# Starting the expert layer's first GELUs early and sharing the gate-logit evacuation between two engines

A Trainium2 kernel in raw Bass, reviewed for correctness before it was run.

## The reference

~~~python
import numpy as np
import jax
import jax.numpy as jnp
def _softmax(x, axis=-1):
    return jax.nn.softmax(x, axis=axis)
def _gelu(x):
    return jax.nn.gelu(x, approximate=True)
def _silu(x):
    return jax.nn.silu(x)
def _sigmoid(x):
    return jax.nn.sigmoid(x)
def _layernorm(x, axis=-1, eps=1e-05):
    m = jnp.mean(x, axis=axis, keepdims=True)
    v = jnp.var(x, axis=axis, keepdims=True)
    return (x - m) / jnp.sqrt(v + eps)
def _scatter_add(tgt, idx, src, axis=0):
    return tgt.at[idx].add(src)
def _segment_sum(src, seg, n):
    return jax.ops.segment_sum(src, seg, n)
kernel_name = 'mk_gps_d1_gnn_r32_0899ed'
def setup_inputs(seed: int=0):
    np.random.seed(seed)
    _w = jnp.asarray
    def _rec_inputs():
        import jax
        import jax.numpy as jnp
        _gk = jax.random.key(seed)
        x = -8.776e-05 + 1 * jax.random.normal(jax.random.fold_in(_gk, 1), (625, 256), jnp.float32)
        src = jax.random.randint(jax.random.fold_in(_gk, 2), (20000,), 0, 625, jnp.int32)
        dst = jax.random.randint(jax.random.fold_in(_gk, 3), (20000,), 0, 625, jnp.int32)
        _o = jnp.argsort(dst, stable=True)
        src = src[_o]
        dst = dst[_o]
        return (x, src, dst)
    x, src, dst = _rec_inputs()
    def _L0_gnn_setup():
        import jax, jax.numpy as jnp
        import numpy as np
        N_NODES = 625
        key = jax.random.key(seed)
        k1, k2, k3, k4 = jax.random.split(key, 4)
        d = 256
        E = 10000
        x = jax.random.normal(k1, (N_NODES, d), dtype=jnp.float32)
        edge_index = jax.random.randint(k2, (2, E), 0, N_NODES, dtype=jnp.int64)
        limit = float(np.sqrt(6.0 / (d + d)))
        W_l = jax.random.uniform(k3, (d, d), dtype=jnp.float32, minval=-limit, maxval=limit)
        W_r = jax.random.uniform(k4, (d, d), dtype=jnp.float32, minval=-limit, maxval=limit)
        b_r = jnp.zeros((d,), dtype=jnp.float32)
        return {'x': x, 'edge_index': edge_index, 'W_l': W_l, 'W_r': W_r, 'b_r': b_r}
    _L0_gnn_all = _L0_gnn_setup()
    _L0_gnn_in = {k: v for k, v in _L0_gnn_all.items() if k in ('W_l', 'W_r', 'b_r')}
    del _L0_gnn_all
    def _L0_mix_setup():
        import jax, jax.numpy as jnp
        import numpy as np
        A, Bc, Cc = (0.5, 1.0, 1.0)
        H = 8
        EPS = 1e-12
        def _normalize(t):
            n = jnp.linalg.norm(t, axis=-1, keepdims=True)
            return t / jnp.maximum(n, EPS)
        key = jax.random.key(seed)
        ks = jax.random.split(key, 5)
        B, N, C = (8, 64, 256)
        D = C // H
        x = jax.random.normal(ks[0], (B, N, C), dtype=jnp.float32)
        Wqkv = jax.random.normal(ks[1], (3 * H * D, C), dtype=jnp.float32) * 0.02
        bqkv = jnp.zeros((3 * H * D,), dtype=jnp.float32)
        Wproj = jax.random.normal(ks[2], (C, H * D), dtype=jnp.float32) * 0.02
        bproj = jnp.zeros((C,), dtype=jnp.float32)
        temperature = jnp.ones((1, H, 1, 1), dtype=jnp.float32)
        return {'x': x, 'Wqkv': Wqkv, 'bqkv': bqkv, 'Wproj': Wproj, 'bproj': bproj, 'temperature': temperature}
    _L0_mix_all = _L0_mix_setup()
    _L0_mix_in = {k: v for k, v in _L0_mix_all.items() if k in ('Wqkv', 'bqkv', 'Wproj', 'bproj', 'temperature')}
    del _L0_mix_all
    def _L0_ffn_setup():
        import jax, jax.numpy as jnp
        import numpy as np
        C = 256
        HID = 1024
        E = 8
        TEMP = 1.0
        key = jax.random.key(seed)
        ks = jax.random.split(key, 7)
        x = jax.random.normal(ks[0], (8, 512, C), dtype=jnp.float32)
        W1 = jax.random.normal(ks[1], (C, HID), dtype=jnp.float32) * 0.02
        b1 = jnp.zeros((HID,), dtype=jnp.float32)
        Wg = jax.random.normal(ks[2], (HID, E), dtype=jnp.float32) * 0.02
        bg = jnp.zeros((E,), dtype=jnp.float32)
        Wd = jax.random.normal(ks[3], (E, HID, C), dtype=jnp.float32) * 0.02
        bd = jnp.zeros((E, C), dtype=jnp.float32)
        return {'x': x, 'W1': W1, 'b1': b1, 'Wg': Wg, 'bg': bg, 'Wd': Wd, 'bd': bd}
    _L0_ffn_all = _L0_ffn_setup()
    _L0_ffn_in = {k: v for k, v in _L0_ffn_all.items() if k in ('W1', 'b1', 'Wg', 'bg', 'Wd', 'bd')}
    del _L0_ffn_all
    return {'x': x, 'src': src, 'dst': dst, 'L0_gnn_W_l': _L0_gnn_in['W_l'], 'L0_gnn_W_r': _L0_gnn_in['W_r'], 'L0_gnn_b_r': _L0_gnn_in['b_r'], 'L0_mix_Wqkv': _L0_mix_in['Wqkv'], 'L0_mix_bqkv': _L0_mix_in['bqkv'], 'L0_mix_Wproj': _L0_mix_in['Wproj'], 'L0_mix_bproj': _L0_mix_in['bproj'], 'L0_mix_temperature': _L0_mix_in['temperature'], 'L0_ffn_W1': _L0_ffn_in['W1'], 'L0_ffn_b1': _L0_ffn_in['b1'], 'L0_ffn_Wg': _L0_ffn_in['Wg'], 'L0_ffn_bg': _L0_ffn_in['bg'], 'L0_ffn_Wd': _L0_ffn_in['Wd'], 'L0_ffn_bd': _L0_ffn_in['bd']}
def reference(x, src, dst, L0_gnn_W_l, L0_gnn_W_r, L0_gnn_b_r, L0_mix_Wqkv, L0_mix_bqkv, L0_mix_Wproj, L0_mix_bproj, L0_mix_temperature, L0_ffn_W1, L0_ffn_b1, L0_ffn_Wg, L0_ffn_bg, L0_ffn_Wd, L0_ffn_bd):
    import jax
    import jax.numpy as jnp
    def _L0_gnn_ref(x, edge_index, W_l, W_r, b_r):
        import jax, jax.numpy as jnp
        import numpy as np
        N_NODES = 625
        src, dst = (edge_index[0], edge_index[1])
        messages = x[src]
        sums = jax.ops.segment_sum(messages, dst, num_segments=N_NODES)
        counts = jax.ops.segment_sum(jnp.ones_like(dst, dtype=x.dtype), dst, num_segments=N_NODES)
        aggr = sums / jnp.maximum(counts, 1.0)[:, None]
        out = aggr @ W_l.T + x @ W_r.T + b_r
        return out
    def _L0_mix_ref(x, Wqkv, bqkv, Wproj, bproj, temperature):
        import jax, jax.numpy as jnp
        import numpy as np
        A, Bc, Cc = (0.5, 1.0, 1.0)
        H = 8
        EPS = 1e-12
        def _normalize(t):
            n = jnp.linalg.norm(t, axis=-1, keepdims=True)
            return t / jnp.maximum(n, EPS)
        B, N, C = x.shape
        D = C // H
        scale = float(D) ** 0.25
        qkv = (x @ Wqkv.T + bqkv).reshape(B, N, 3, H, D)
        qkv = jnp.transpose(qkv, (2, 0, 3, 1, 4))
        q, k, v = (qkv[0], qkv[1], qkv[2])
        q = q * scale
        v1 = jnp.concatenate([jnp.ones((B, H, N, 1), dtype=v.dtype), v], axis=-1)
        qn = _normalize(q) * (scale * temperature)
        kn = _normalize(k) * scale
        vN = v1 / N
        kv_mod = jnp.einsum('bhni,bhnj,bhne->bhije', kn, kn, vN)
        kv = jnp.einsum('bhnd,bhne->bhde', kn, vN)
        vsum = jnp.sum(vN, axis=-2)[:, :, None, :]
        y = A * jnp.einsum('bhni,bhnj,bhije->bhne', qn, qn, kv_mod) + scale ** 2 * Bc * jnp.einsum('bhnd,bhde->bhne', qn, kv) + scale ** 4 * Cc * vsum
        y_norm, y = (y[..., :1], y[..., 1:])
        y = y / y_norm
        out = jnp.transpose(y, (0, 2, 1, 3)).reshape(B, N, H * D)
        return out @ Wproj.T + bproj
    def _L0_ffn_ref(x, W1, b1, Wg, bg, Wd, bd):
        import jax, jax.numpy as jnp
        import numpy as np
        C = 256
        HID = 1024
        E = 8
        TEMP = 1.0
        orig_shape = x.shape
        xf = x.reshape(-1, orig_shape[-1])
        H = jax.nn.gelu(xf @ W1 + b1, approximate=False)
        probs = jax.nn.softmax((H @ Wg + bg) / TEMP, axis=-1)
        assign = jnp.argmax(probs, axis=-1)
        out = jnp.zeros_like(xf)
        for e in range(Wd.shape[0]):
            y = H @ Wd[e] + bd[e]
            sel = (assign == e)[:, None]
            out = out + jnp.where(sel, probs[:, e:e + 1] * y, 0.0)
        return out.reshape(orig_shape)
    edge_index = jnp.stack([src, dst])
    xn = _layernorm(x, axis=-1)
    x = x + _L0_gnn_ref(xn, edge_index, L0_gnn_W_l, L0_gnn_W_r, L0_gnn_b_r) + _L0_mix_ref(xn[None], L0_mix_Wqkv, L0_mix_bqkv, L0_mix_Wproj, L0_mix_bproj, L0_mix_temperature)[0]
    x = x + _L0_ffn_ref(_layernorm(x, axis=-1)[None], L0_ffn_W1, L0_ffn_b1, L0_ffn_Wg, L0_ffn_bg, L0_ffn_Wd, L0_ffn_bd)[0]
    return x
_drawn_inputs = setup_inputs
def setup_inputs(seed=0):
    import zlib
    import numpy as np
    out = dict(_drawn_inputs(seed))
    spreads = {'L0_gnn_b_r': (0.0, 0.1),
     'L0_mix_bqkv': (0.0, 0.384),
     'L0_mix_bproj': (0.0, 0.1),
     'L0_mix_temperature': (1.0, 0.6),
     'L0_ffn_b1': (0.0, 0.793),
     'L0_ffn_bg': (0.0, 0.542),
     'L0_ffn_bd': (0.0, 0.8)}
    factors = {'L0_mix_Wqkv': 8.0,
     'L0_mix_Wproj': 2.706,
     'L0_ffn_W1': 3.789,
     'L0_ffn_Wg': 4.095,
     'L0_ffn_Wd': 4.634}
    for name, (base, spread) in spreads.items():
        noise = np.random.default_rng([zlib.crc32(name.encode()), seed]).standard_normal(out[name].shape)
        drawn = base * np.exp(spread * noise) if base else spread * noise
        out[name] = jnp.asarray(drawn.astype(out[name].dtype))
    for name, factor in factors.items():
        out[name] = (out[name] * factor).astype(out[name].dtype)
    return out
~~~

## The kernel before

This version passed the check below.

Parts that the change does not touch are left out, as marked.

~~~python
from contextlib import ExitStack
import concourse.bass as bass
from concourse import mybir
F32 = mybir.dt.float32
F16 = mybir.dt.float16
BF16 = mybir.dt.bfloat16
I32 = mybir.dt.int32
U32 = mybir.dt.uint32
ALU = mybir.AluOpType
ACT = mybir.ActivationFunctionType
AX = mybir.AxisListType
P = 128
LN_EPS = 1e-5
NORM_EPS = 1e-12
def gps_layer(nc, x, edges, w_qkv, b_qk, b_v, w_lr, b_r, w_proj, b_proj, temp,
              w1, b1, wg, bg, wd, bd, rows_sorted, out):
    N, C = out.shape
    TP = 125
    T = N // TP
    KC = C // P
    NCH = edges.shape[2]
    GC = 5
    NG = NCH // GC
    OHB = 7
    OHW = TP * (T - 1) + P
    H = temp.shape[1]
    D = C // H
    HG = P // D
    SC2 = float(D) ** 0.5
    SC = SC2 ** 0.5
    HID = w1.shape[2]
    KH = HID // P
    E = bg.shape[0]
    HALF = [(0, (N + 1) // 2), ((N + 1) // 2, N)]
    HW = HALF[0][1]
    BANK = 512
    SPLIT = [(0, BANK), (BANK, N)]
    EB = 4
    EVEN = 112
    assert EB <= T
    assert N == T * TP and NG * GC == NCH and H == 2 * HG
    with ExitStack() as ctx:
        def sb(name, shape, dt=F32):
            return ctx.enter_context(nc.sbuf_tensor(name, shape, dt))
        def sem(name):
            return ctx.enter_context(nc.semaphore(name))
        ps = ctx.enter_context(nc.psum_tensor("ps", [P, 8, BANK], F32))
# ... lines 48 to 67 left out
        WD = E * KH * C
        OH = OHB * 2 * GC * OHW // 2
        BIG = 2 * KH * N
# ... lines 71 to 98 left out
        QB = P + 1
# ... lines 100 to 109 left out
        RW = C + rows_sorted.shape[1]
        row = sb("row", [TP, T, RW])
        RK = rows_sorted.shape[1]
# ... lines 113 to 129 left out
        MA = sb("MA", [P, 2, P])
# ... lines 131 to 135 left out
        NGB = 4
# ... lines 137 to 140 left out
        PW = N + N % 2
        lgT = yT_sb[:, 0:N]
        perm = at_sb[0:TP, 0:T * PW // 2].bitcast(BF16).rearrange("p (t n) -> p t n", t=T)
        xs = qk_sb[0:TP, 0:3 * T * C // 2].bitcast(BF16).rearrange("p (i t c) -> p i t c", i=3, t=T)
        A = at_sb[0:TP, :].rearrange("p (t n) -> p t n", t=T)
        AT = big[0:TP, 0:T * N].rearrange("p (s n) -> p s n", s=T)
# ... lines 147 to 164 left out
        STEPS = T + E - 1
# ... lines 166 to 179 left out
        in_w1 = sem("in_w1")
        in_gate = sem("in_gate")
        in_wd = sem("in_wd")
        in_bd = sem("in_bd")
        zeros_ready = sem("zeros_ready")
        ids_ready = sem("ids_ready")
        ident_ready = sem("ident_ready")
        ranks_ready = sem("ranks_ready")
        consts_ready = sem("consts_ready")
        node_ready = sem("node_ready")
        pool_chain = sem("pool_chain")
        dve_chain = sem("dve_chain")
        flag_rows = sem("flag_rows")
        flag_sum = sem("flag_sum")
        flags_ready = sem("flags_ready")
        oh_ready = sem("oh_ready")
        steps_ready = sem("steps_ready")
        wg_zero = sem("wg_zero")
        AT_ps = sem("AT_ps")
        AT_copied_a = sem("AT_copied_a")
        AT_copied_v = sem("AT_copied_v")
        lgT_ps = sem("lgT_ps")
        lgT_copied = sem("lgT_copied")
        sq_ready = sem("sq_ready")
        var2_ready = sem("var2_ready")
        std2_ready = sem("std2_ready")
        xn2_ready = sem("xn2_ready")
        x2T_ps = sem("x2T_ps")
        x2T_ready = sem("x2T_ready")
        xs_ready = sem("xs_ready")
        perm_ready = sem("perm_ready")
        oh_free = sem("oh_free")
        var_ready = sem("var_ready")
        std_ready = sem("std_ready")
        xn_ready = sem("xn_ready")
        scales_ready = sem("scales_ready")
        A_done = sem("A_done")
        A_copied_a = sem("A_copied_a")
        A_copied_v = sem("A_copied_v")
        A_ready = sem("A_ready")
        b7_full = sem("b7_full")
        b7_free = sem("b7_free")
        half_ready = sem("half_ready")
        sums_ready = sem("sums_ready")
# ... lines 224 to 249 left out
        x2_ready = sem("x2_ready")
        f_ps = sem("f_ps")
        h_ready = sem("h_ready")
        lg_ps = sem("lg_ps")
# ... lines 254 to 266 left out
        AW = TP + 1
        TW = (T - 1) * TP
        def a_last(t):
            return ps[:, 5 + t // 4, P * (t % 4):P * (t % 4) + AW]
        def sum_parts():
            for t in range(T):
# ... lines 273 to 275 left out
        def at_block(s, t):
            return ps[0:TP, s, TP * t:TP * (t + 1)] if t < 4 else ps[0:TP, 5 + s // 4, TP * (s % 4):TP * (s % 4 + 1)]
        def at_parts():
            for s in range(T):
                yield AT[:, s, 0:TW], ps[0:TP, s, 0:TW]
            yield AT[:, 0:4, TW:N], ps[0:TP, 5, 0:TW].rearrange("p (s n) -> p s n", n=TP)
            yield AT[:, 4, TW:N], ps[0:TP, 6, 0:TP]
        def act_steps(g):
            return 3
        QKV_BANKS = (7, 4, 5, 6)
        JOB_M = 0
        JOB_QKT = JOB_M + 1
        JOB_U = JOB_QKT + T
        JOB_N = JOB_U + 4
        JOBS = JOB_N + 4
        FIRST = 3
        halves = [(hg, hf) for hg in range(2) for hf in range(2)]
        def groups_past(job):
            return [g for g in (OHB + 2 * job, OHB + 2 * job + 1) if g < NG]
        def x_bank(j):
            return ps[:, 4 + j, :]
        def x2T_bank(t):
            return ps[:, (4, 5, 6, 3, 4)[t], 0:KC * TP].rearrange("p (c n) -> p c n", c=KC)
        RP_BANKS = ((0, 7), (2, 1))
        LGT_PARTS = ((0, 2 * TP), (2 * TP, N))
        ACT_AT = (0, 1, 2, 4)
        EARLY_SPLIT = ((0, TW), (TW, N))
        def f_at(again, k):
            return 2 * BANK * ((k + 1 - again) % 2)
        FIRST_PARTS = ((0, KH // 2), (KH // 2, KH - 1), (KH - 1, KH))
        units = [(hg, hf, m, pr) for hg in range(2) for hf in range(2) for m in range(T) for pr in range(2)]
        SLOTS = 3
        block = ctx.enter_context(nc.Block())
        @block.sync
        def _(sp):
            sp.dma_start(edges_sb[:, :, :], edges).then_inc(in_e, 16)
            sp.wait_ge(in_x, 16)
            sp.dma_start(wqkv_sb[:, :, :], w_qkv).then_inc(in_wqkv, 16)
            sp.dma_start(bqk_all[:, :], b_qk.partition_broadcast(P)).then_inc(in_bqk, 16)
            sp.dma_start(wlr_sb[:, :, :], w_lr).then_inc(in_wlr, 16)
            sp.dma_start(br_all[:, :], b_r.partition_broadcast(P)).then_inc(in_bias, 16)
            sp.dma_start(bproj_all[:, :], b_proj.partition_broadcast(P)).then_inc(in_bias, 16)
            sp.dma_start(temp_all[:, :], temp.partition_broadcast(P)).then_inc(in_bias, 16)
            sp.dma_start(bv_sb[:, :], b_v).then_inc(in_bv, 16)
            sp.dma_start(wproj_sb[:, :, :], w_proj).then_inc(in_wproj, 16)
            sp.dma_start(w1_sb[:, :, :], w1).then_inc(in_w1, 16)
            sp.dma_start(b1_sb[:, :], b1).then_inc(in_gate, 16)
            sp.wait_ge(wg_zero, 1)
            sp.dma_start(wg_sb[:, :, 0:E], wg).then_inc(in_gate, 16)
            sp.dma_start(bg_col[0:E, :], bg).then_inc(in_gate, 16)
            sp.wait_ge(A_ready, T + 1)
            for e in range(E):
# ... lines 328 to 335 left out
        def _(pool):
# ... lines 337 to 373 left out
            pool.wait_ge(flag_read, 1)
            step(nc.gpsimd.tensor_tensor(edge_tiles[:, :, 0:2], edge_tiles[:, :, 0:2], edge_tiles[:, :, 2:4], ALU.add))
            step(nc.gpsimd.tensor_tensor(edge_tiles[:, :, 0], edge_tiles[:, :, 0], edge_tiles[:, :, 1], ALU.add))
            first, last = edge_tiles[:, 0, 0], edge_tiles[:, 1, 0]
            step(nc.gpsimd.tensor_tensor(span[:, :], last, first, ALU.subtract))
            step(nc.gpsimd.tensor_scalar(two_code[:, :], span[:, :], 0.0, 8.0, ALU.is_gt, ALU.mult))
            step(nc.gpsimd.tensor_scalar(more_code[:, :], span[:, :], 1.0, 128.0, ALU.is_gt, ALU.mult))
            step(nc.gpsimd.tensor_tensor(two_code[:, :], two_code[:, :], last, ALU.mult))
            step(nc.gpsimd.tensor_tensor(more_code[:, :], more_code[:, :], first, ALU.add))
            step(nc.gpsimd.tensor_tensor(two_code[:, :], two_code[:, :], more_code[:, :], ALU.add))
            step(nc.gpsimd.tensor_tensor(between[:, :, :], tile_of[:, :, :], first[:, None, :].broadcast_to([1, T, NG]),
                                         ALU.subtract))
# ... lines 386 to 393 left out
            pool.wait_ge(in_bias, 48)
            step(nc.gpsimd.tensor_tensor(br_sb[:, :], br_sb[:, :], bproj_sb[:, :], ALU.add))
            for t in range(T):
                ins = nc.gpsimd.tensor_tensor(xb[:, t, :], x_sb[:, t, :], br_sb[:, :], ALU.add)
# ... lines 398 to 411 left out
        def _(act):
            act.dma_start(x_all[:, :, :], x).then_inc(in_x, 16)
            act.wait_ge(root_ready, 1)
            nc.scalar.activation(root[:, :], root[:, :], ACT.Sqrt)
            def step_rows(g, first, last):
                for j in range(first, last):
                    ins = nc.scalar.activation(oh[:, g % OHB, 0, j, :], ids_m1[:, :], ACT.Sign,
                                               bias=half_src[:, g * GC + j:g * GC + j + 1])
                return ins
            def fill(g):
                if g >= OHB:
                    act.wait_ge(oh_free, g - OHB + 1)
                step_rows(g, 0, act_steps(g)).then_inc(steps_ready, 1)
            def fill_past(job):
                for g in groups_past(job):
                    fill(g)
            def square(t):
                act.wait_ge(qk_ready, t + 1)
                nc.scalar.activation(sq[:, t, :].rearrange("p (b c) -> p b c", b=4), qk[:, t, :, 0:P], ACT.Square
                                     ).then_inc(sq_ready, 1)
            act.wait_ge(ids_ready, 1)
            act.wait_ge(half_ready, 1)
            step_rows(0, 0, 2)
            act.wait_ge(var_ready, 1)
            nc.scalar.activation(rstd[:, :], rstd[:, :], ACT.Sqrt).then_inc(std_ready, 1)
            step_rows(0, 2, act_steps(0)).then_inc(steps_ready, 1)
            for j in range(3):
                own = slice(2 * TP * j, min(2 * TP * (j + 1), N))
                act.wait_ge(xT_ps, j + 1)
                nc.scalar.copy(xnT[:, :, own], x_bank(j)[:, 0:KC * (own.stop - own.start)].rearrange(
                    "p (c n) -> p c n", c=KC)).then_inc(xT_copied, 1)
# ... lines 443 to 445 left out
            for t in range(T):
                act.wait_ge(qkv_ps, T + t + 1)
                nc.scalar.copy(vz[:, t, 0:2 * C], ps[0:TP, QKV_BANKS[(T + t) % 4], :]).then_inc(vz_ready, 1)
                if t == 0:
                    act.wait_ge(sums_ready, 1)
                    nc.scalar.activation(nrm[:, :, 0, :], nrm[:, :, 0, :], ACT.Sqrt, scale=SC2)
                    nc.scalar.activation(nrm[:, :, 1, :], nrm[:, :, 1, :], ACT.Sqrt).then_inc(std_ready, 1)
            fill(T + 1)
            fill_past(JOB_M)
            for j in range(T):
                act.wait_ge(b7_full, JOB_QKT + j + 1)
                nc.scalar.copy(qkT[:, 4 * TP * j:4 * TP * (j + 1)], ps[:, 7, 0:4 * TP]).then_inc(b7_free, 1)
                fill_past(JOB_QKT + j)
            for j in range(4):
                fill_past(JOB_U + j)
            act.wait_ge(consts_ready, 1)
            for j, (hg, hf) in enumerate(halves):
                lo, hi = HALF[hf]
                act.wait_ge(b7_full, JOB_N + j + 1)
                nc.scalar.activation(rn[:, hg, lo:hi], ps[:, 7, 0:hi - lo], ACT.Identity, bias=base_col[:, :]
                                     ).then_inc(b7_free, 1)
                fill_past(JOB_N + j)
            act.wait_ge(A_done, 1)
            for n, (sums, banks) in enumerate(sum_parts()):
                if n % 2 == 0:
                    nc.scalar.copy(sums, banks).then_inc(A_copied_a, 1)
            for u, (hg, hf, m, pr) in enumerate(units):
                lo, hi = HALF[hf]
                w = hi - lo
                act.wait_ge(s_ps, u // 2 + 1)
                if u >= NGB:
                    act.wait_ge(g_used, (u - NGB) // 2 + 1)
                b = 2 * (u % SLOTS)
                nc.scalar.activation(gsq[:, u % NGB, :, 0:w], ps[0:TP, b:b + 2, 0:w], ACT.Square,
                                     bias=sc2_col[0:TP, :]).then_inc(g_ready, 1)
            for n, (counts, blocks) in enumerate(at_parts()):
                if n in ACT_AT:
                    act.wait_ge(AT_ps, min(n + 1, T))
                    nc.scalar.copy(counts, blocks).then_inc(AT_copied_a, 1)
            def root_of(t):
                act.wait_ge(var2_ready, t + 1)
                nc.scalar.activation(rstd[:, t:t + 1], rstd[:, t:t + 1], ACT.Sqrt).then_inc(std2_ready, 1)
            def x2T_copy(t):
                act.wait_ge(x2T_ps, t + 1)
                nc.scalar.copy(x2nT[:, :, TP * t:TP * (t + 1)], x2T_bank(t)).then_inc(x2T_ready, 1)
            root_of(0)
            root_of(1)
            for t in range(2, T):
                x2T_copy(t - 2)
                root_of(t)
            x2T_copy(T - 2)
            x2T_copy(T - 1)
            act.wait_ge(in_gate, 48)
            def hidden(again):
                for k in range(KH):
                    act.wait_ge(f_ps, again * KH + k + 1)
                    at = f_at(again, k)
                    if not again and k < 2:
                        for n, (lo, hi) in enumerate(EARLY_SPLIT):
                            ins = nc.scalar.activation(hT[:, k, lo:hi], psf[:, at + BANK * n:at + BANK * n + hi - lo],
                                                       ACT.Gelu, bias=b1_sb[:, k:k + 1])
                    else:
                        ins = nc.scalar.activation(hT[:, k, :], psf[:, at:at + N], ACT.Gelu, bias=b1_sb[:, k:k + 1])
                    ins.then_inc(h_ready, 1)
            hidden(0)
            act.wait_ge(ex_in, 1)
            nc.scalar.activation(ex[:, :, :], lg[:, :, :], ACT.Exp).then_inc(ex_ready, 1)
            for c in range(KC):
                act.wait_ge(xsT_ps, c + 1)
                nc.scalar.copy(x2nT[:, c, :], psf[:, 1024 * c:1024 * c + N]).then_inc(xsT_ready, 1)
            hidden(1)
            act.wait_ge(stair_ready, 1)
            act.wait_ge(h_ready, 2 * KH)
            for n in range(EB, STEPS):
                first = act.value_load(stair[0:1, 1, n:n + 1], max_val=(T - 1) * TP)
                act.wait_ge(e_ps, n - EB + 1)
                nc.scalar.copy(hT_step[:, n % EB, :, :], hT[:, :, bass.ds(first, TP)]).then_inc(hT_staged, 1)
        @block.vector
        def _(dve):
            made = [0]
            def step(ins):
                made[0] += 1
                ins.then_inc(dve_chain, 1)
                dve.wait_ge(dve_chain, made[0])
            nc.vector.memset(root[:, :], 1.0).then_inc(root_ready, 1)
            step(nc.vector.memset(sc2_col[:, :], SC2))
            step(nc.vector.memset(bg_col[:, :], 0.0))
            nc.vector.memset(wg_sb[:, :, :], 0.0).then_inc(wg_zero, 1)
            dve.wait_ge(in_e, 16)
            nc.vector.tensor_copy(src_f[:, :], src_i[:, :])
            step(nc.vector.tensor_copy(dst_f[:, :], dst_i[:, :]))
            nc.vector.tensor_scalar(half_src[:, :], src_f[:, :], -1.0, 0.5, ALU.mult, ALU.add).then_inc(half_ready, 1)
            dve.wait_ge(in_x, 16)
            for t in range(T):
# ... lines 540 to 543 left out
            step(ins)
            nc.vector.tensor_scalar(rstd[:, :], mv[:, :, 1], LN_EPS, None, ALU.add).then_inc(var_ready, 1)
            for k in range(1, T):
                ins = nc.vector.tensor_scalar(ge[:, k - 1].rearrange("p g j -> p (g j)"), dst_f[:, :], float(TP * k), None,
# ... lines 548 to 569 left out
            def biased(t):
                dve.wait_ge(qkv_ps, t + 1)
                nc.vector.tensor_tensor(qk[:, t, :, 0:P], ps[0:TP, QKV_BANKS[t % 4], :].rearrange("p (b c) -> p b c", b=4),
                                        bqk_sb[:, :].rearrange("p (b c) -> p b c", b=4), ALU.add).then_inc(qk_ready, 1)
            def head_sums(t):
                dve.wait_ge(sq_ready, t + 1)
                return nc.vector.tensor_reduce(nrm[:, t].rearrange("p w h -> p (w h)"),
                                               sq[:, t, :].rearrange("p (h d) -> p h d", d=D), AX.X, ALU.add)
            fill(0)
            dve.wait_ge(in_bqk, 16)
# ... lines 580 to 618 left out
            for j in range(T):
                fill_past(JOB_QKT + j)
            for j, (hg, hf) in enumerate(halves):
                lo, hi = HALF[hf]
                dve.wait_ge(b7_full, JOB_U + j + 1)
                nc.vector.scalar_tensor_tensor(uq[:, hg, lo:hi], ps[:, 7, 0:hi - lo], ks[:, hg:hg + 1],
                                               qT[:, hg, lo:hi], ALU.add, ALU.mult).then_inc(b7_free, 1)
                fill_past(JOB_U + j)
            for j in range(4):
                fill_past(JOB_N + j)
            dve.wait_ge(A_done, 1)
            for n, (sums, banks) in enumerate(sum_parts()):
                if n % 2:
                    nc.vector.tensor_copy(sums, banks).then_inc(A_copied_v, 1)
# ... lines 633 to 648 left out
            for k in range(4):
                hg, (lo, hi) = k // 2, HALF[k % 2]
                dve.wait_ge(g_used, T * (k + 1))
                nc.vector.scalar_tensor_tensor(yT[:, hg, lo:hi], ps[:, 6 + k % 2, 0:hi - lo], vs[:, hg:hg + 1],
                                               rn[:, hg, lo:hi], ALU.add, ALU.mult).then_inc(y_left, 1)
                dve.wait_ge(y_left, k + 1)
                nc.vector.tensor_scalar(yT[:, hg, lo:hi], yT[:, hg, lo:hi], bv_sb[:, hg:hg + 1], None, ALU.add
                                        ).then_inc(y_ready, 1)
                if k == 0:
                    step(nc.vector.reciprocal(rn[:, 1, :], rn[:, 1, :]))
            for n, (counts, blocks) in enumerate(at_parts()):
                if n not in ACT_AT:
                    dve.wait_ge(AT_ps, min(n + 1, T))
                    nc.vector.tensor_copy(counts, blocks).then_inc(AT_copied_v, 1)
            dve.wait_ge(xb_ready, 1)
            for t in range(T):
                a, rest = (ps[0:TP, b, :] for b in RP_BANKS[t % 2])
                dve.wait_ge(rest_ps, t + 1)
                step(nc.vector.tensor_tensor(xb[:, t, :], xb[:, t, :], rest[:, 0:C], ALU.add))
                dve.wait_ge(rp_ps, t + 1)
                nc.vector.scalar_tensor_tensor(x2[:, t, :], a[:, 0:C], cnt[:, t:t + 1], xb[:, t, :],
                                               ALU.mult, ALU.add).then_inc(x2_ready, 1)
                dve.wait_ge(x2_ready, t + 1)
                step(nc.vector.bn_stats(bn[:, t, :], x2[:, t, :]))
                step(nc.vector.bn_aggr(mv[:, t, :], bn[:, t, :]))
                nc.vector.tensor_scalar(rstd[:, t:t + 1], mv[:, t, 1:2], LN_EPS, None, ALU.add).then_inc(var2_ready, 1)
                dve.wait_ge(std2_ready, t + 1)
                step(nc.vector.reciprocal(rstd[:, t:t + 1], rstd[:, t:t + 1]))
                nc.vector.tensor_scalar(x2n[:, t, :], x2[:, t, :], mv[:, t, 0:1], rstd[:, t:t + 1],
                                        ALU.subtract, ALU.mult).then_inc(xn2_ready, 1)
            dve.wait_ge(xn2_ready, T)
            step(nc.vector.tensor_copy(xs[:, 0], x2n))
            step(nc.vector.tensor_tensor(v[:, :, :], x2n, xs[:, 0], ALU.subtract))
            step(nc.vector.tensor_copy(xs[:, 1], v[:, :, :]))
            step(nc.vector.tensor_tensor(v[:, :, :], v[:, :, :], xs[:, 1], ALU.subtract))
            nc.vector.tensor_copy(xs[:, 2], v[:, :, :]).then_inc(xs_ready, 1)
            step(nc.vector.tensor_reduce(part_sum[:, :], ident[:, :].rearrange("p (j d) -> p d j", d=D)[:, 0:E, :],
                                         AX.X, ALU.add))
            dve.wait_ge(in_gate, 48)
            dve.wait_ge(lgT_ps, 1)
            for lo, hi in LGT_PARTS:
                nc.vector.tensor_scalar(lgT[:, lo:hi], psf[:, 4 * BANK + lo:4 * BANK + hi], bg_col[:, :], None, ALU.add
                                        ).then_inc(lgT_copied, 1)
            dve.wait_ge(lg_ps, 1)
            lg_ps_all = ps[0:TP, 6, 0:T * E].rearrange("p (t e) -> p t e", e=E)
            step(nc.vector.tensor_reduce(mx[:, :], lg_ps_all, AX.X, ALU.max))
            mxb = mx[:, :, None].broadcast_to([TP, T, E])
            nc.vector.tensor_tensor(lg[:, :, :], lg_ps_all, mxb, ALU.subtract).then_inc(ex_in, 1)
            dve.wait_ge(ex_in, 1)
            step(nc.vector.scalar_tensor_tensor(eq[:, :, :], lg[:, :, :], 0.0,
                                                erank[:, None, :].broadcast_to([TP, T, E]),
                                                ALU.is_equal, ALU.mult))
            step(nc.vector.tensor_reduce(rk[:, :], eq[:, :, :], AX.X, ALU.max))
            nc.vector.tensor_tensor(eq[:, :, :], eq[:, :, :], rk[:, :, None].broadcast_to([TP, T, E]),
                                    ALU.is_equal).then_inc(rank_in, 1)
            dve.wait_ge(rank_in, 1)
            dve.wait_ge(ex_ready, 1)
            step(nc.vector.tensor_reduce(se[:, :], ex[:, :, :], AX.X, ALU.add))
            step(nc.vector.reciprocal(se[:, :], se[:, :]))
            nc.vector.tensor_tensor(selp, eq[:, :, :], se[:, :, None].broadcast_to([TP, T, E]), ALU.mult)
            dve.wait_ge(rank_ps, 1)
            pre = ps[0:TP, 5, 0:T * E].rearrange("p (t e) -> p e t", e=E)
            step(nc.vector.tensor_copy(tot[:, 1:E * T + 1].rearrange("p (e t) -> p e t", e=E),
                                       ps[0:TP, 7, 0:T * E].rearrange("p (t e) -> p e t", e=E)))
            step(nc.vector.tensor_tensor_scan(ahead[:, :, :].rearrange("p e t -> p (e t)"), ones_c[0:TP, 0:T * E],
                                              tot[:, 0:E * T], 0.0, ALU.mult, ALU.add))
            step(nc.vector.tensor_tensor(at_e[:, :, :], ahead[:, :, :], pre, ALU.add))
            step(nc.vector.tensor_tensor(at_e[:, :, :], at_e[:, :, :], eq[:, :, :].rearrange("p t e -> p e t"),
                                         ALU.mult))
            step(nc.vector.tensor_reduce(pos_f[:, :], at_e[:, :, :].rearrange("p e t -> p t e"), AX.X, ALU.add))
            nc.vector.tensor_copy(pos[:, :], pos_f[:, :]).then_inc(pos_ready, 1)
            for t in range(T):
                nc.vector.tensor_scalar(perm[:, t, :], node_ids[:, 0:PW], pos_f[:, t:t + 1], None, ALU.is_equal
                                        ).then_inc(perm_ready, 1)
            step(nc.vector.tensor_tensor(past[:, :, :], ahead[0:1, 1:E, 0:1].broadcast_to([1, E - 1, T - 1]),
                                         thr[0:1, None, 1:T].broadcast_to([1, E - 1, T - 1]), ALU.is_gt))
            step(nc.vector.tensor_reduce(end_at[:, :], past[:, :, :], AX.X, ALU.add))
            step(nc.vector.tensor_tensor(end_at[:, :], end_at[:, :], erank[0:1, 0:E - 1], ALU.subtract))
            step(nc.vector.tensor_tensor(ended[:, :, :], step_m[:, :, None].broadcast_to([1, STEPS, E - 1]),
                                         end_at[:, None, :].broadcast_to([1, STEPS, E - 1]), ALU.is_gt))
            step(nc.vector.tensor_reduce(stair_e[:, :], ended[:, :, :], AX.X, ALU.add))
            step(nc.vector.scalar_tensor_tensor(stair_t[:, :], step_m[:, :], float(E), stair_e[:, :],
                                                ALU.add, ALU.subtract))
            nc.vector.tensor_copy(stair_f[:, 0, :], stair_e[:, :])
            nc.vector.tensor_scalar(stair_f[:, 1, :], stair_t[:, :], float(TP), None, ALU.mult)
            nc.vector.tensor_scalar(stair_f[:, 4, :], stair_e[:, :], float(C), None, ALU.mult)
            step(nc.vector.tensor_scalar(stair_f[:, 2, :], stair_t[:, :], float(RW), float(C), ALU.mult, ALU.add))
            step(nc.vector.scalar_tensor_tensor(stair_f[:, 3, :], stair_f[:, 2, :], float(C), stair_e[:, :],
                                                ALU.add, ALU.add))
            nc.vector.tensor_copy(stair[:, :, :], stair_f[:, :, :]).then_inc(stair_ready, 1)
            dve.wait_ge(stair_ready, 1)
            firsts = [dve.value_load(stair[0:1, 1, n:n + 1], max_val=(T - 1) * TP) for n in range(EB)]
            for k0, k1 in FIRST_PARTS:
                dve.wait_ge(h_ready, KH + k1)
                for n, first in enumerate(firsts):
                    nc.vector.tensor_copy(hT_step[:, n, k0:k1, :], hT[:, k0:k1, bass.ds(first, TP)]
                                          ).then_inc(first_staged, 1)
            dve.wait_ge(rows_back, 32)
# ... lines 747 to 749 left out
            for n in range(STEPS):
# ... lines 751 to 757 left out
                step(nc.vector.scalar_tensor_tensor(tile_x2, bd_all[:, bass.ds(at_bd, C)], tile_prob, tile_x2,
                                                    ALU.mult, ALU.add))
                dve.wait_ge(e_ps, n + 1)
                nc.vector.scalar_tensor_tensor(tile_x2, ps[0:TP, 4 + n % EB, 0:C], tile_prob, tile_x2,
                                               ALU.mult, ALU.add).then_inc(acc_ready, 1)
        @block.tensor
        def _(pe):
# ... lines 765 to 771 left out
            for j in range(3):
                first, last = 2 * j, min(2 * j + 2, T)
                pe.wait_ge(xn_ready, last)
                for c in range(KC):
                    for t in range(first, last):
                        at = TP * (c * (last - first) + t - first)
                        ins = nc.tensor.transpose(x_bank(j)[:, at:at + TP], xn[:, t, P * c:P * (c + 1)],
                                                  ident[0:TP, 0:TP])
                ins.then_inc(xT_ps, 1)
# ... lines 781 to 941 left out
            for s in range(T):
                for t in range(T):
                    ins = nc.tensor.transpose(at_block(s, t), A[:, t, TP * s:TP * (s + 1)], ident[0:TP, 0:TP])
                ins.then_inc(AT_ps, 1)
            def x2_transposed(t):
                pe.wait_ge(xn2_ready, t + 1)
                if t >= 4:
# ... lines 949 to 954 left out
            for t in range(T):
# ... lines 956 to 959 left out
                for c in range(KC):
                    mm(ps[0:TP, b2, 0:C], xnT[:, c, own], wlr_sb[:, c, C:2 * C], start=(c == 0), stop=False)
                for c in range(KC):
                    ins = mm(ps[0:TP, b2, 0:C], yT[:, c, own], wproj_sb[:, c, :], start=False, stop=(c == KC - 1))
                ins.then_inc(rest_ps, 1)
                if t == 0:
                    pe.wait_ge(AT_copied_a, 4)
                    pe.wait_ge(AT_copied_v, 3)
                    pe.wait_ge(A_ready, T + 1)
                for s in range(T):
                    ins = mm(ps[0:TP, b, 0:C], AT[:, s, own], z[:, s, :], start=(s == 0), stop=(s == T - 1))
                ins.then_inc(rp_ps, 1)
                if t >= 2:
                    x2_transposed(t - 2)
            x2_transposed(T - 2)
            def first_hidden(k, part):
                lo, hi = EARLY_SPLIT[part]
                at = f_at(0, k) + BANK * part
                for c in range(KC):
                    ins = mm(psf[:, at:at + hi - lo], w1_sb[:, c, P * k:P * (k + 1)], x2nT[:, c, lo:hi],
                             start=(c == 0), stop=(c == KC - 1))
                if part:
                    ins.then_inc(f_ps, 1)
            def kept_busy(n):
                for _ in range(n):
                    mm(ps[:, 3, :], zeros[:, 0:P], zeros[:, :], start=True, stop=True)
            def hidden(again):
                for k in range(KH):
                    at = f_at(again, k)
                    if k >= 2:
                        pe.wait_ge(h_ready, again * KH + k - 1)
                    if not again and k < 2:
                        first_hidden(k, 1)
                        continue
                    if again and k == 0:
                        for c in range(KC):
                            pe.wait_ge(xsT_ready, c + 1)
                            for lo, hi in SPLIT:
                                ins = mm(psf[:, at + lo:at + hi], w1_sb[:, c, 0:P], x2nT[:, c, lo:hi],
                                         start=(c == 0), stop=(c == KC - 1), skip_group_check=True)
                        ins.then_inc(f_ps, 1)
                        continue
                    if not again and k == KH // 2 + 2:
                        gate(0)
                    for lo, hi in SPLIT:
                        for c in range(KC):
                            ins = mm(psf[:, at + lo:at + hi],
                                     w1_sb[:, c, P * k:P * (k + 1)], x2nT[:, c, lo:hi],
                                     start=(c == 0), stop=(c == KC - 1))
                    ins.then_inc(f_ps, 1)
            def gate(half):
                pe.wait_ge(h_ready, 4 * (half + 1))
                for lo, hi in SPLIT:
                    for i in range(4):
                        k = 4 * half + i
                        ins = mm(psf[D * i:D * (i + 1), 4 * BANK + lo:4 * BANK + hi], wg_sb[:, k, :], hT[:, k, lo:hi],
                                 start=(half == 0), stop=(half == 1), tile_position=(0, D * i),
                                 skip_group_check=True)
                if half:
                    ins.then_inc(lgT_ps, 1)
            pe.wait_ge(in_w1, 16)
            pe.wait_ge(in_gate, 48)
            pe.wait_ge(x2T_ready, T - 1)
            first_hidden(0, 0)
            pe.wait_ge(x2_ready, T)
            first_hidden(1, 0)
            x2_transposed(T - 1)
            pe.wait_ge(x2T_ready, T)
            hidden(0)
            gate(1)
            kept_busy(2)
            for t in range(T):
                pe.wait_ge(lgT_copied, 1 if t < 2 else 2)
                ins = mm(ps[0:TP, 6, E * t:E * (t + 1)], lgT[:, TP * t:TP * (t + 1)], part_sum[:, :],
                         start=True, stop=True)
            ins.then_inc(lg_ps, 1)
            kept_busy(4)
            pe.wait_ge(rank_in, 1)
            sel = eq[:, :, :].rearrange("p t e -> p (t e)")
            mm(ps[0:TP, 5, 0:T * E], tri_b[:, :], sel, start=True, stop=True)
            mm(ps[0:TP, 7, 0:T * E], ones_b[:, :], sel, start=True, stop=True).then_inc(rank_ps, 1)
            kept_busy(6)
            pe.wait_ge(xs_ready, 1)
            for c in range(KC):
                for lo, hi in SPLIT:
                    for n in range(3 * T):
                        if c == 0 and lo == 0 and n < T:
                            pe.wait_ge(perm_ready, n + 1)
                        ins = mm(psf[:, 1024 * c + lo:1024 * c + hi], xs[:, n // T, n % T, P * c:P * (c + 1)],
                                 perm[:, n % T, lo:hi], start=(n == 0), stop=(n == 3 * T - 1))
                ins.then_inc(xsT_ps, 1)
            hidden(1)
            pe.wait_ge(in_wd, 16 * E)
            pe.wait_ge(stair_ready, 1)
            for n in range(STEPS):
# ... lines 1055 to 1058 left out
                for k in range(KH):
                    if n < EB:
                        for part, (k0, _) in enumerate(FIRST_PARTS):
                            if k == k0:
                                pe.wait_ge(first_staged, EB * part + n + 1)
                    ins = mm(ps[0:TP, 4 + n % EB, 0:C], hT_step[:, n % EB, k, :],
                             wd_sb[:, bass.ds(e, 1), k, :], start=(k == 0), stop=(k == KH - 1))
                ins.then_inc(e_ps, 1)
_OUT = (625, 256)
def kernel(**inputs):
# ... lines 1069 to 1072 left out
    def rows(w, k):
        return np.ascontiguousarray(w.reshape(k, 128, -1).transpose(1, 0, 2))
    def partitions(rows_of_tiles):
        return np.concatenate([rows_of_tiles, np.zeros((3,) + rows_of_tiles.shape[1:], rows_of_tiles.dtype)])
    tp = 125
    arrays = {
# ... lines 1079 to 1096 left out
    args = [nc.dram_tensor(f"in_{n}", v.shape, mybir.dt.from_np(v.dtype), kind="ExternalInput").ap()
            for n, v in arrays.items()]
    out = nc.dram_tensor("out_0", _OUT, F32, kind="ExternalOutput").ap()
    rows_sorted = nc.dram_tensor("rows_sorted", (625, 265), F32, kind="Internal").ap()
    gps_layer(nc, *args, rows_sorted, out)
    r = run_bass_kernel_spmd(nc, [{f"in_{n}": v for n, v in arrays.items()}], core_ids=[0])
    return r.results[0]["out_0"]
~~~

## The change

The change shortens the path from the second layer norm to the expert ranking. ScalarE loads its GELU table ahead of need and evaluates the first 500 columns of hidden blocks 0 and 1 once TensorE has finished them, signalled by a new semaphore `f_early`, block 0's while the last node tile is still being normalised and transposed. The gate logits are laid out as 375 columns in bank 4 and 250 in bank 5, so VectorE evacuates one part while ScalarE evacuates the other. TensorE then waits for each part only where it first reads it.

~~~diff
--- before.py
+++ after.py
@@ -198,9 +198,11 @@
         AT_ps = sem("AT_ps")
         AT_copied_a = sem("AT_copied_a")
         AT_copied_v = sem("AT_copied_v")
         lgT_ps = sem("lgT_ps")
-        lgT_copied = sem("lgT_copied")
+        lgT_copied_a = sem("lgT_copied_a")
+        lgT_copied_v = sem("lgT_copied_v")
+        f_early = sem("f_early")
         sq_ready = sem("sq_ready")
         var2_ready = sem("var2_ready")
         std2_ready = sem("std2_ready")
         xn2_ready = sem("xn2_ready")
@@ -296,9 +298,12 @@
             return ps[:, 4 + j, :]
         def x2T_bank(t):
             return ps[:, (4, 5, 6, 3, 4)[t], 0:KC * TP].rearrange("p (c n) -> p c n", c=KC)
         RP_BANKS = ((0, 7), (2, 1))
-        LGT_PARTS = ((0, 2 * TP), (2 * TP, N))
+        LGT_PARTS = ((0, 3 * TP), (3 * TP, N))
+        def lgT_bank(part):
+            lo, hi = LGT_PARTS[part]
+            return ps[:, 4 + part, 0:hi - lo]
         ACT_AT = (0, 1, 2, 4)
         EARLY_SPLIT = ((0, TW), (TW, N))
         def f_at(again, k):
             return 2 * BANK * ((k + 1 - again) % 2)
@@ -489,26 +494,39 @@
                 act.wait_ge(x2T_ps, t + 1)
                 nc.scalar.copy(x2nT[:, :, TP * t:TP * (t + 1)], x2T_bank(t)).then_inc(x2T_ready, 1)
             root_of(0)
             root_of(1)
-            for t in range(2, T):
+            for t in range(2, T - 1):
                 x2T_copy(t - 2)
                 root_of(t)
+            x2T_copy(T - 3)
             x2T_copy(T - 2)
+            root_of(T - 1)
+            nc.scalar.activation(root[:, :], root[:, :], ACT.Gelu)
+            act.wait_ge(in_gate, 48)
+            def first_gelu(k, part):
+                lo, hi = EARLY_SPLIT[part]
+                at = f_at(0, k) + BANK * part
+                return nc.scalar.activation(hT[:, k, lo:hi], psf[:, at:at + hi - lo], ACT.Gelu, bias=b1_sb[:, k:k + 1])
+            act.wait_ge(f_early, 1)
+            first_gelu(0, 0)
             x2T_copy(T - 1)
-            act.wait_ge(in_gate, 48)
+            act.wait_ge(f_early, 2)
+            first_gelu(1, 0)
             def hidden(again):
                 for k in range(KH):
                     act.wait_ge(f_ps, again * KH + k + 1)
                     at = f_at(again, k)
                     if not again and k < 2:
-                        for n, (lo, hi) in enumerate(EARLY_SPLIT):
-                            ins = nc.scalar.activation(hT[:, k, lo:hi], psf[:, at + BANK * n:at + BANK * n + hi - lo],
-                                                       ACT.Gelu, bias=b1_sb[:, k:k + 1])
+                        ins = first_gelu(k, 1)
                     else:
                         ins = nc.scalar.activation(hT[:, k, :], psf[:, at:at + N], ACT.Gelu, bias=b1_sb[:, k:k + 1])
                     ins.then_inc(h_ready, 1)
             hidden(0)
+            lo, hi = LGT_PARTS[1]
+            act.wait_ge(lgT_ps, 1)
+            nc.scalar.activation(lgT[:, lo:hi], lgT_bank(1), ACT.Identity, bias=bg_col[:, :]
+                                 ).then_inc(lgT_copied_a, 1)
             act.wait_ge(ex_in, 1)
             nc.scalar.activation(ex[:, :, :], lg[:, :, :], ACT.Exp).then_inc(ex_ready, 1)
             for c in range(KC):
                 act.wait_ge(xsT_ps, c + 1)
@@ -685,11 +703,11 @@
             step(nc.vector.tensor_reduce(part_sum[:, :], ident[:, :].rearrange("p (j d) -> p d j", d=D)[:, 0:E, :],
                                          AX.X, ALU.add))
             dve.wait_ge(in_gate, 48)
             dve.wait_ge(lgT_ps, 1)
-            for lo, hi in LGT_PARTS:
-                nc.vector.tensor_scalar(lgT[:, lo:hi], psf[:, 4 * BANK + lo:4 * BANK + hi], bg_col[:, :], None, ALU.add
-                                        ).then_inc(lgT_copied, 1)
+            lo, hi = LGT_PARTS[0]
+            nc.vector.tensor_scalar(lgT[:, lo:hi], lgT_bank(0), bg_col[:, :], None, ALU.add
+                                    ).then_inc(lgT_copied_v, 1)
             dve.wait_ge(lg_ps, 1)
             lg_ps_all = ps[0:TP, 6, 0:T * E].rearrange("p (t e) -> p t e", e=E)
             step(nc.vector.tensor_reduce(mx[:, :], lg_ps_all, AX.X, ALU.max))
             mxb = mx[:, :, None].broadcast_to([TP, T, E])
@@ -977,10 +995,9 @@
                 at = f_at(0, k) + BANK * part
                 for c in range(KC):
                     ins = mm(psf[:, at:at + hi - lo], w1_sb[:, c, P * k:P * (k + 1)], x2nT[:, c, lo:hi],
                              start=(c == 0), stop=(c == KC - 1))
-                if part:
-                    ins.then_inc(f_ps, 1)
+                ins.then_inc(f_ps if part else f_early, 1)
             def kept_busy(n):
                 for _ in range(n):
                     mm(ps[:, 3, :], zeros[:, 0:P], zeros[:, :], start=True, stop=True)
             def hidden(again):
@@ -1008,29 +1025,32 @@
                                      start=(c == 0), stop=(c == KC - 1))
                     ins.then_inc(f_ps, 1)
             def gate(half):
                 pe.wait_ge(h_ready, 4 * (half + 1))
-                for lo, hi in SPLIT:
+                for part, (lo, hi) in enumerate(LGT_PARTS):
                     for i in range(4):
                         k = 4 * half + i
-                        ins = mm(psf[D * i:D * (i + 1), 4 * BANK + lo:4 * BANK + hi], wg_sb[:, k, :], hT[:, k, lo:hi],
+                        ins = mm(ps[D * i:D * (i + 1), 4 + part, 0:hi - lo], wg_sb[:, k, :], hT[:, k, lo:hi],
                                  start=(half == 0), stop=(half == 1), tile_position=(0, D * i),
                                  skip_group_check=True)
                 if half:
                     ins.then_inc(lgT_ps, 1)
             pe.wait_ge(in_w1, 16)
             pe.wait_ge(in_gate, 48)
             pe.wait_ge(x2T_ready, T - 1)
             first_hidden(0, 0)
+            x2_transposed(T - 1)
             pe.wait_ge(x2_ready, T)
             first_hidden(1, 0)
-            x2_transposed(T - 1)
             pe.wait_ge(x2T_ready, T)
             hidden(0)
             gate(1)
             kept_busy(2)
             for t in range(T):
-                pe.wait_ge(lgT_copied, 1 if t < 2 else 2)
+                if t == 0:
+                    pe.wait_ge(lgT_copied_v, 1)
+                if t == 3:
+                    pe.wait_ge(lgT_copied_a, 1)
                 ins = mm(ps[0:TP, 6, E * t:E * (t + 1)], lgT[:, TP * t:TP * (t + 1)], part_sum[:, :],
                          start=True, stop=True)
             ins.then_inc(lg_ps, 1)
             kept_busy(4)
~~~

## The check

The check is the build for the chip, then a run in the instruction-level simulator with its race detector on. The run must end, and the outputs must be finite and agree with the reference within bounds. The ways it can end:

A. it passes
B. a data race: two accesses to the same memory (SBUF, PSUM or DRAM) that nothing orders, a PSUM bank conflict among them
C. a semaphore race: a wait that different increments can meet, or an increment or clear that is not ordered with a wait and can change what the wait sees
D. deadlock or hang: instructions wait on each other for ever, whether the build finds the cycle, the simulator stops, or the run times out
E. NaN or inf turns up in an output or on the way
F. wrong values: finite, but they differ from the reference by more than the check allows
G. a read of memory that was never written or still holds another tile's data, or an access out of bounds
H. the build refuses the kernel: no space, an operand or instruction that the hardware rules do not allow, or a check of the builder such as low-precision accumulation
I. the chip stops the program with an error

## The review, before the run

Numbers used: N=625, TP=125, T=5, KH=8, TW=500. `f_at(0,0)` is bank 2 and `f_at(0,1)` is bank 0. `x2T_bank` is 4,5,6,3,4.

**Deadlock in the reordered ScalarE stream.** The order is now root 0, root 1, copy 0, root 2, copy 1, root 3, copy 2, copy 3, root 4, dummy Gelu, `f_early` 1, gelu(0,0), copy 4, `f_early` 2, gelu(1,0).
- Copy 3 now precedes root 4. It needs `x2T_ps` 4, so TensorE needs `xn2_ready` 4, which needs only root 3.
- `first_hidden(0, 0)` needs `x2T_ready` 4, that is copies 0 to 3, all issued before the `f_early` wait.
- Copy 4 needs `x2_transposed(4)`. TensorE issues that straight after `first_hidden(0, 0)`, and it needs `xn2_ready` 5, hence root 4, already issued.
- `first_hidden(1, 0)` needs `x2_ready` 5, which precedes root 4 on VectorE.
- `in_gate` reaches 48 from three DMAs that depend on none of this.

No cycle.

**Counts.** `f_early` gets exactly two increments, from part 0 of k=0 and k=1. `f_ps` still gets one per k, from part 1. `h_ready` for k<2 is raised by `first_gelu(k, 1)`, issued after `first_gelu(k, 0)` on the same in-order engine, so it covers both halves. All five copies still occur in order, so the meaning of `x2T_ready` is unchanged.

**PSUM banks, early phase.**
- Bank 2: VectorE's last read is at t=3, before `xn2_ready` 4, which `x2_transposed(3)` waited for.
- Bank 0: last read at t=4, covered by `pe.wait_ge(x2_ready, T)`.
- Bank 3: copy 3's read is covered by `x2T_ready` 4.
- Bank 4: copy 0 is drained before transpose 4, and copy 4 is covered by `x2T_ready` 5 before `gate(0)`.
- While ScalarE reads bank 2, TensorE can write 4 and 0; it writes 3 and 1 only after `x2T_ready` 5. Its return to 2/3 waits for `h_ready` 1, and to 0/1 for `h_ready` 2.

**Earlier writes of hT.** The backing storage of `hT` is not shown and may share `big` with `AT`. `f_early` follows every aggregation matmul on TensorE, so reads of `AT`, `z`, `xnT` and `yT` are over. ScalarE has also seen `var2_ready` 5, so VectorE's reads of `xb` and `cnt` are over. What newly overlaps mainly uses `x2`, `x2n`, `mv`, `rstd`, `x2nT` and `w1_sb`. Of these, `x2n`, `x2nT` and `w1_sb` were already read beside GELU writes in the passing version, and `x2` is needed later. This place deserves the least trust, because the layout is hidden.

**x2nT.** `first_hidden(k, 0)` reads columns 0 to 499; copy 4 writes 500 to 624. Part 1 waits for `x2T_ready` 5.

**Gate layout.** The parts are (0,375) and (375,625), each in its own bank. Per the Trainium skill's "PSUM — Partial Sum Buffer" page, a starting matmul clears flags per bank and 32-partition quadrant. Each (part, i) pair has its own bank × quadrant, so no start disturbs another group. Nothing else writes banks 4 and 5 between `gate(0)` and `gate(1)`.

**lgT evacuation.** VectorE reads bank 4 and ScalarE bank 5, both after `lgT_ps`, into disjoint columns. Tiles 0 to 2 are exactly columns 0 to 374, behind `lgT_copied_v`; tiles 3 and 4 are behind `lgT_copied_a`. `part_sum` is finished before `lgT_copied_v`. The later rank matmul into bank 5 follows the `lgT_copied_a` wait. `bg_col` is zeroed before `wg_zero`, then loaded under `in_gate`, which ScalarE has waited for.

**Dummy Gelu on `root`.** It reads ScalarE's own early Sqrt result with no direct wait. Later ScalarE increments (`std2_ready`) pass through VectorE and TensorE back to `x2T_ps`, which ScalarE awaits, so the write is ordered. The value stays finite.

**Numerics and build.** Identity with bias is the same fp32 addition. Widths 375 and 250 fit a bank, and the old 113-column piece was odd too. Two net new semaphores are a small addition.

A 91%, B 4%, C 1%, D 1%, E 0.5%, F 1%, G 0.5%, H 1%, I 0%.

Forecast: A

## The result

The version passed the check. It also gave the right result on a Trainium2 chip.

## An earlier try

An earlier version of this change failed with a data race:

~~~text
PsumBankConflict: PSUM bank conflict (core 0): Activation READ(ps) and the earlier DVE READ(ps) both use PSUM bank 4, partitions 0-31, and nothing orders them: the earlier instruction is DVE instruction #349 and engine Activation is only synchronized with DVE instructions through #342. Two engines may not access one 2048-byte PSUM bank within the same 32-partition quadrant at the same time, reads included and whether or not their bytes overlap (here partitions 0-127 on DVE and 0-127 on Activation): the bank is one single-ported RAM per partition and the hardware does not arbitrate. On trn2 the NEFF runs to completion and NRT reports TRAINIUM_NC_ERROR_TYPE_PSUM_COLLISION (NRT_EXEC_COMPLETED_WITH_ERR, code 1004), a colliding read can return corrupted data and a colliding Activation or DVE write is mostly dropped; measured for every pairing of a PE write, an Activation read or write and a DVE read or write in one block, clean across quadrants and across banks. Order the two with a semaphore wait, or put them on different banks. (neuron-cc's scheduler fences such pairs, in a pass concourse does not run; Tile serializes the accesses to each PSUM bank.)
[cut]
~~~

From that version to this one:

~~~diff
--- before.py
+++ after.py
@@ -293,19 +293,22 @@
         FIRST = 3
         halves = [(hg, hf) for hg in range(2) for hf in range(2)]
         def groups_past(job):
             return [g for g in (OHB + 2 * job, OHB + 2 * job + 1) if g < NG]
         def x_bank(j):
             return ps[:, 4 + j, :]
         def x2T_bank(t):
             return ps[:, (4, 5, 6, 3, 4)[t], 0:KC * TP].rearrange("p (c n) -> p c n", c=KC)
         RP_BANKS = ((0, 7), (2, 1))
-        LGT_PARTS = ((0, 2 * TP), (2 * TP, N))
+        LGT_PARTS = ((0, 3 * TP), (3 * TP, N))
+        def lgT_bank(part):
+            lo, hi = LGT_PARTS[part]
+            return ps[:, 4 + part, 0:hi - lo]
         ACT_AT = (0, 1, 2, 4)
         EARLY_SPLIT = ((0, TW), (TW, N))
         def f_at(again, k):
             return 2 * BANK * ((k + 1 - again) % 2)
         FIRST_PARTS = ((0, KH // 2), (KH // 2, KH - 1), (KH - 1, KH))
         units = [(hg, hf, m, pr) for hg in range(2) for hf in range(2) for m in range(T) for pr in range(2)]
         SLOTS = 3
         block = ctx.enter_context(nc.Block())
         @block.sync
@@ -515,19 +518,19 @@
                     at = f_at(again, k)
                     if not again and k < 2:
                         ins = first_gelu(k, 1)
                     else:
                         ins = nc.scalar.activation(hT[:, k, :], psf[:, at:at + N], ACT.Gelu, bias=b1_sb[:, k:k + 1])
                     ins.then_inc(h_ready, 1)
             hidden(0)
             lo, hi = LGT_PARTS[1]
             act.wait_ge(lgT_ps, 1)
-            nc.scalar.activation(lgT[:, lo:hi], psf[:, 4 * BANK + lo:4 * BANK + hi], ACT.Identity, bias=bg_col[:, :]
+            nc.scalar.activation(lgT[:, lo:hi], lgT_bank(1), ACT.Identity, bias=bg_col[:, :]
                                  ).then_inc(lgT_copied_a, 1)
             act.wait_ge(ex_in, 1)
             nc.scalar.activation(ex[:, :, :], lg[:, :, :], ACT.Exp).then_inc(ex_ready, 1)
             for c in range(KC):
                 act.wait_ge(xsT_ps, c + 1)
                 nc.scalar.copy(x2nT[:, c, :], psf[:, 1024 * c:1024 * c + N]).then_inc(xsT_ready, 1)
             hidden(1)
             act.wait_ge(stair_ready, 1)
             act.wait_ge(h_ready, 2 * KH)
@@ -696,19 +699,19 @@
             step(nc.vector.tensor_tensor(v[:, :, :], x2n, xs[:, 0], ALU.subtract))
             step(nc.vector.tensor_copy(xs[:, 1], v[:, :, :]))
             step(nc.vector.tensor_tensor(v[:, :, :], v[:, :, :], xs[:, 1], ALU.subtract))
             nc.vector.tensor_copy(xs[:, 2], v[:, :, :]).then_inc(xs_ready, 1)
             step(nc.vector.tensor_reduce(part_sum[:, :], ident[:, :].rearrange("p (j d) -> p d j", d=D)[:, 0:E, :],
                                          AX.X, ALU.add))
             dve.wait_ge(in_gate, 48)
             dve.wait_ge(lgT_ps, 1)
             lo, hi = LGT_PARTS[0]
-            nc.vector.tensor_scalar(lgT[:, lo:hi], psf[:, 4 * BANK + lo:4 * BANK + hi], bg_col[:, :], None, ALU.add
+            nc.vector.tensor_scalar(lgT[:, lo:hi], lgT_bank(0), bg_col[:, :], None, ALU.add
                                     ).then_inc(lgT_copied_v, 1)
             dve.wait_ge(lg_ps, 1)
             lg_ps_all = ps[0:TP, 6, 0:T * E].rearrange("p (t e) -> p t e", e=E)
             step(nc.vector.tensor_reduce(mx[:, :], lg_ps_all, AX.X, ALU.max))
             mxb = mx[:, :, None].broadcast_to([TP, T, E])
             nc.vector.tensor_tensor(lg[:, :, :], lg_ps_all, mxb, ALU.subtract).then_inc(ex_in, 1)
             dve.wait_ge(ex_in, 1)
             step(nc.vector.scalar_tensor_tensor(eq[:, :, :], lg[:, :, :], 0.0,
                                                 erank[:, None, :].broadcast_to([TP, T, E]),
@@ -1017,41 +1020,41 @@
                         gate(0)
                     for lo, hi in SPLIT:
                         for c in range(KC):
                             ins = mm(psf[:, at + lo:at + hi],
                                      w1_sb[:, c, P * k:P * (k + 1)], x2nT[:, c, lo:hi],
                                      start=(c == 0), stop=(c == KC - 1))
                     ins.then_inc(f_ps, 1)
             def gate(half):
                 pe.wait_ge(h_ready, 4 * (half + 1))
-                for lo, hi in SPLIT:
+                for part, (lo, hi) in enumerate(LGT_PARTS):
                     for i in range(4):
                         k = 4 * half + i
-                        ins = mm(psf[D * i:D * (i + 1), 4 * BANK + lo:4 * BANK + hi], wg_sb[:, k, :], hT[:, k, lo:hi],
+                        ins = mm(ps[D * i:D * (i + 1), 4 + part, 0:hi - lo], wg_sb[:, k, :], hT[:, k, lo:hi],
                                  start=(half == 0), stop=(half == 1), tile_position=(0, D * i),
                                  skip_group_check=True)
                 if half:
                     ins.then_inc(lgT_ps, 1)
             pe.wait_ge(in_w1, 16)
             pe.wait_ge(in_gate, 48)
             pe.wait_ge(x2T_ready, T - 1)
             first_hidden(0, 0)
             x2_transposed(T - 1)
             pe.wait_ge(x2_ready, T)
             first_hidden(1, 0)
             pe.wait_ge(x2T_ready, T)
             hidden(0)
             gate(1)
             kept_busy(2)
             for t in range(T):
                 if t == 0:
                     pe.wait_ge(lgT_copied_v, 1)
-                if t == 2:
+                if t == 3:
                     pe.wait_ge(lgT_copied_a, 1)
                 ins = mm(ps[0:TP, 6, E * t:E * (t + 1)], lgT[:, TP * t:TP * (t + 1)], part_sum[:, :],
                          start=True, stop=True)
             ins.then_inc(lg_ps, 1)
             kept_busy(4)
             pe.wait_ge(rank_in, 1)
             sel = eq[:, :, :].rearrange("p t e -> p (t e)")
             mm(ps[0:TP, 5, 0:T * E], tri_b[:, :], sel, start=True, stop=True)
             mm(ps[0:TP, 7, 0:T * E], ones_b[:, :], sel, start=True, stop=True).then_inc(rank_ps, 1)
~~~

## Why

The decisive place is the shared evacuation of the gate logits, because an earlier try failed there. That try split at column 250 and kept the logits contiguous from `4 * BANK`. VectorE's part, columns 0 to 249, lay in bank 4. ScalarE's part, columns 250 to 624, took columns 250 to 511 of bank 4 and then 113 columns of bank 5.

Both engines started after `lgT_ps` with nothing between them. The tool reported "Activation READ(ps) and the earlier DVE READ(ps) both use PSUM bank 4". The columns were disjoint and both accesses were reads, which did not help. The version before the change had the same storage but only VectorE read it, so a part could cross a bank boundary safely.

This version cures it by layout. `return ps[:, 4 + part, 0:hi - lo]` with `LGT_PARTS = ((0, 3 * TP), (3 * TP, N))` puts 375 columns in bank 4 and 250 in bank 5. VectorE reads `lgT_bank(0)` and ScalarE reads `lgT_bank(1)`, so no order between the reads is needed. `gate` writes the same places through `ps[D * i:D * (i + 1), 4 + part, 0:hi - lo]`.

Each of the eight (part, i) groups has its own bank and 32-partition quadrant. The starting matmul of one group therefore cannot clear another's written-bits, the rule on the Trainium skill's "PSUM — Partial Sum Buffer" page. Between `gate(0)` and `gate(1)` only banks 0 to 3 are written.

The waits moved with the split. Tiles 0 to 2 read `lgT` columns 0 to 374 behind `lgT_copied_v`; tile 3 starts at column 375, behind `if t == 3:` on `lgT_copied_a`. Keeping the old split with the wait at `t == 3` would let tile 2 read columns 250 to 374 before ScalarE was known to have written them (not run). The later rank matmul into bank 5 also follows that wait.

The reordered ScalarE stream does not deadlock.
- `root_of(T - 1)` stands before `act.wait_ge(f_early, 1)` and before `x2T_copy(T - 1)`.
- `first_hidden(0, 0)` needs `x2T_ready` 4, from copies 0 to 3, which ScalarE issues first.
- `x2_transposed(T - 1)` needs `xn2_ready` 5, hence `std2_ready` 5.

Suppose `root_of(T - 1)` stood after `x2T_copy(T - 1)`. ScalarE would then wait at the copy for TensorE's last transpose, TensorE for VectorE's normalised tile, and VectorE for that later square root (not run).

The early GELUs keep the counts. `f_early` rises twice, for part 0 of blocks 0 and 1, while `f_ps` still rises once per block. The first halves raise no `h_ready`; `first_gelu(k, 1)` does, after `first_gelu(k, 0)` on the same engine. So `h_ready` 1 still means banks 2 and 3 have both been read before block 2 overwrites them. An extra `h_ready` on the first half would have released block 2 and the gate early (not run).

The first-half matmuls read columns 0 to 499 of `x2nT`, and copy 4 writes 500 to 624. Bank 2's last VectorE read, on trip 3, precedes `xn2_ready` 4, and bank 0's last read is covered by `pe.wait_ge(x2_ready, T)`.

Two things stay open. The storage behind `hT` is left out above, so its safety beside the last trip's `mv`, `rstd` and `x2n` rests on the race detector's silence. No timings are shown, so whether the early `ACT.Gelu` on `root` saves a table load on the critical path is not settled.

## On a chip

A chip run of this version gave the right result, so correctness there is not left open for that run; whether the overlap saves time is, since nothing shown measures it. For the earlier layout, the tool message says that on trn2 such a conflict lets the program run to completion with status 1004 and possibly corrupted reads; no chip run of that layout is shown.

## The review in hindsight

The forecast was right. The deciding step was laying the parts out as "(0,375) and (375,625), each in its own bank" and then stating "VectorE reads bank 4 and ScalarE bank 5, both after `lgT_ps`". That is exactly the pair the earlier try got wrong, and the review closed it from the column numbers. It also matched tiles 0 to 2 and 3 to 4 to the two new semaphores.

The deadlock trace put `root_of(T - 1)` ahead of the waits that depend on it, which closes the other large risk.

One step is thinner than it reads. The review lists `x2`, `x2n`, `mv`, `rstd`, `x2nT` and `w1_sb` as newly overlapping the early GELU writes, but then argues only for `x2n`, `x2nT`, `w1_sb` and `x2`. `mv` and `rstd` were left without an argument. Since the allocation lines are left out, that point rests on the passing run, and the review did name this area as the one to trust least.

## What to carry to other kernels

When a PSUM evacuation that one engine did alone is shared between two, compute the bank of the first and last column of each part; the earlier try failed on two reads of disjoint columns in one bank. A cut that suits the tiles need not suit the banks, so give each engine's part its own bank, or order the two with a semaphore. Then move the consumer's waits to the first tile that reads each new part.
